# A change to a kernel

A Trainium2 kernel in Tile for eight cores. Each change is traced through the code before it is run; then its result is given, and at the end why.

## The inputs

From the reference program:

~~~python
kernel_name = 'mk_macaron_d1_jaxref_r8_e4ce5d'
~~~

The reference program's inputs, by name, type and shape, before any split over the cores:

~~~text
L0_attn_x: bfloat16 [2, 512, 256]
L0_attn_ln1_g: bfloat16 [256]
L0_attn_ln1_b: bfloat16 [256]
L0_attn_ln2_g: bfloat16 [256]
L0_attn_ln2_b: bfloat16 [256]
L0_attn_tm_decay: bfloat16 [256]
L0_attn_tm_first: bfloat16 [256]
L0_attn_tm_mk: bfloat16 [1, 1, 256]
L0_attn_tm_mv: bfloat16 [1, 1, 256]
L0_attn_tm_mr: bfloat16 [1, 1, 256]
L0_attn_Wk: bfloat16 [256, 256]
L0_attn_Wv: bfloat16 [256, 256]
L0_attn_Wr: bfloat16 [256, 256]
L0_attn_Wo: bfloat16 [256, 256]
L0_attn_cm_mk: bfloat16 [1, 1, 256]
L0_attn_cm_mr: bfloat16 [1, 1, 256]
L0_attn_Wkey: bfloat16 [1024, 256]
L0_attn_Wval: bfloat16 [256, 1024]
L0_attn_Wcr: bfloat16 [256, 256]
L0_ffn_router_w: bfloat16 [8, 256]
L0_ffn_shared_gate: bfloat16 [176, 256]
L0_ffn_shared_up: bfloat16 [176, 256]
L0_ffn_shared_down: bfloat16 [256, 176]
L0_ffn_w_gate: bfloat16 [8, 176, 256]
L0_ffn_w_up: bfloat16 [8, 176, 256]
L0_ffn_w_down: bfloat16 [8, 256, 176]
~~~

## The kernel

This version passes the check below.

~~~python
import concourse.bass as bass
from concourse import mybir
from concourse.libnrt import PhysicalAddress, get_dma_mask_from_physical, logical_to_physical_core_id
BF = mybir.dt.bfloat16
F32 = mybir.dt.float32
ALU = mybir.AluOpType
ACT = mybir.ActivationFunctionType
EPS = 1e-5
NT = 130
T1 = 129
G = 65
LN_SET = "natural_log_exp_and_others"
EXP_SET = "exp_and_others"
def input_shard_spec():
    one = (("core_a", "core_b", "hbm"), None, None)
    return {"L0_ffn_w_down": one, "L0_ffn_w_up": one}
def kernel(tc, ins, outs):
    nc = tc.nc
    out = outs[0]
    with (
        tc.sbuf_pool(name="sb", bufs=1) as sb,
        tc.tile_pool(name="pT", bufs=3, space=bass.MemoryType.PSUM) as ppT,
        tc.tile_pool(name="pG", bufs=2, space=bass.MemoryType.PSUM) as ppG,
        tc.tile_pool(name="pU", bufs=2, space=bass.MemoryType.PSUM) as ppU,
        tc.tile_pool(name="pA", bufs=1, space=bass.MemoryType.PSUM) as ppA,
    ):
        _emit(tc, nc, ins, out, sb, ppT, ppG, ppU, ppA)
def _emit(tc, nc, ins, out, sb, ppT, ppG, ppU, ppA):
    every = sb.tile([128, 8, 256], BF, name="every")
    with tc.manual_schedule():
        _compute(tc, nc, ins, every, sb, ppT, ppG, ppU, ppA)
    nc.sync.dma_start(out=out.rearrange("b t h -> (b t) h").rearrange("(r p) h -> p r h", p=128), in_=every[:])
def _compute(tc, nc, ins, every, sb, ppT, ppG, ppU, ppA):
    V, S, P, PE, SP = nc.vector, nc.scalar, nc.gpsimd, nc.tensor, nc.sync
    x_rows = ins["L0_attn_x"].rearrange("b t h -> (b t) h")
    def T(shape, name, dt=F32):
        return sb.tile(shape, dt, name=name)
    idf = T([128, 128], "idf")
    idb = T([128, 128], "idb", BF)
    wg_n = T([128, 11, 256], "wg_n", BF)
    wu_n = T([88, 2, 256], "wu_n", BF)
    wuT = T([128, 8, 16, 11, 2], "wuT", BF)
    wd_n = T([128, 2, 176], "wd_n", BF)
    wdT = T([128, 11, 256], "wdT", BF)
    sg_n = T([88, 2, 256], "sg_n", BF)
    su_n = T([88, 2, 256], "su_n", BF)
    sd_n = T([128, 2, 176], "sd_n", BF)
    xn = T([G, 2, 256], "xn", BF)
    hm = T([128, 3], "hm")
    rw_n = T([8, 256], "rw_n", BF)
    wg_dr = ins["L0_ffn_w_gate"].rearrange("e i h -> (e i) h").rearrange("(p n) h -> p n h", n=11)
    pid = SP.partition_id()
    S.preload_act_table_set(LN_SET)
    P.memset(idf[:], 1.0)
    P.affine_select(out=idf[:], in_=idf[:], pattern=[[-1, 128]], compare_op=ALU.is_equal, fill=0.0, base=0, channel_multiplier=1)
    V.memset(every[:], 0.0)
    gather = tc.collective(replica_groups=[list(range(8))], shared_outs=[wuT[:], wdT[:], every[:]], sems=3)
    cc = gather.__enter__()
    P.dma_start(out=rw_n[:], in_=ins["L0_ffn_router_w"][:])
    P.dma_start(out=wg_n[:, 3:7], in_=wg_dr[:, 3:7])
    P.dma_start(out=sg_n[:], in_=ins["L0_ffn_shared_gate"].rearrange("(p n) h -> p n h", n=2))
    P.dma_start(out=su_n[:], in_=ins["L0_ffn_shared_up"].rearrange("(p n) h -> p n h", n=2))
    S.dma_start(out=wu_n[:], in_=ins["L0_ffn_w_up"].rearrange("o (k p) h -> p (o k) h", k=2))
    S.dma_start(out=wd_n[:], in_=ins["L0_ffn_w_down"].rearrange("e (p c) i -> p (e c) i", c=2))
    S.dma_start(out=wg_n[:, 0:3], in_=wg_dr[:, 0:3])
    SP.dma_start(out=xn[2:G, 0, :], in_=x_rows[bass.ds(pid * 128, 63), :])
    SP.dma_start(out=xn[0:2, 0, :], in_=x_rows[bass.ds((pid * 128 + 1022) % 1024, 2), :])
    SP.dma_start(out=xn[:, 1, :], in_=x_rows[bass.ds(pid * 128 + 63, 65), :])
    SP.dma_start(out=wg_n[:, 7:11], in_=wg_dr[:, 7:11])
    SP.dma_start(out=sd_n[:], in_=ins["L0_ffn_shared_down"].rearrange("(p c) i -> p c i", c=2))
    PN = ["ln1_g", "ln1_b", "ln2_g", "ln2_b", "tm_mk", "tm_mv", "tm_mr", "cm_mk", "cm_mr"]
    NP = len(PN)
    pr = T([NP, 256], "pr", BF)
    for i, k in enumerate(PN):
        a = ins["L0_attn_" + k]
        SP.dma_start(out=pr[i : i + 1, :], in_=a.rearrange("a b h -> (a b) h") if len(a.shape) == 3 else a[:].unsqueeze(0))
    tfr = T([1, 256], "tfr", BF)
    SP.dma_start(out=tfr[:], in_=ins["L0_attn_tm_first"][:].unsqueeze(0))
    sq_n, sqT = {}, {}
    for k in ("Wk", "Wr", "Wv", "Wo", "Wcr"):
        sq_n[k] = T([128, 2, 256], "n_" + k, BF)
        sqT[k] = T([128, 2, 128, 2], k + "T", BF)
    key_n = T([128, 8, 256], "key_n", BF)
    val_n = T([128, 2, 1024], "val_n", BF)
    for k in ("Wk", "Wr", "Wv", "Wo"):
        SP.dma_start(out=sq_n[k][:], in_=ins["L0_attn_" + k].rearrange("(p c) h -> p c h", c=2))
    SP.dma_start(out=key_n[:], in_=ins["L0_attn_Wkey"].rearrange("(p n) h -> p n h", n=8))
    SP.dma_start(out=sq_n["Wcr"][:], in_=ins["L0_attn_Wcr"].rearrange("(p c) h -> p c h", c=2))
    SP.dma_start(out=val_n[:], in_=ins["L0_attn_Wval"].rearrange("(p c) i -> p c i", c=2))
    wz = T([128, 256], "wz", BF)
    V.memset(wz[:], 0.0)
    epsc = T([128, 2], "epsc")
    V.memset(epsc[:, 0:1], EPS)
    V.memset(epsc[:, 1:2], EPS * EPS)
    ones = T([128, 128], "ones", BF)
    V.memset(ones[:], 1.0 / 256)
    one_r = T([1, T1], "one_r", BF)
    V.memset(one_r[:], 1.0)
    V.tensor_copy(out=idb[:], in_=idf[:])
    hmt = T([128, 8, 3], "hmt")
    V.memset(hmt[:], 1.0)
    V.memset(hmt[:, 0::4, 0], 0.0)
    V.memset(hmt[0:2, 0::4, 1], 0.0)
    vpid = V.partition_id()
    V.tensor_copy(out=hm[:].unsqueeze(1), in_=hmt[:, bass.ds(vpid, 1), :])
    def keep_warm(k, pool=ppT, tag="T"):
        w = pool.tile([128, 256], F32, name="warm", tag=tag)
        for i in range(k):
            PE.matmul(w[:], lhsT=wz[:, 0:128], rhs=wz[:], start=True, stop=True)
    def evac(eng, dst, src, scale=None):
        if eng is V:
            if scale is None:
                V.tensor_copy(out=dst, in_=src)
            else:
                V.tensor_scalar(out=dst, in0=src, scalar1=scale, scalar2=None, op0=ALU.mult)
        else:
            S.activation(out=dst, in_=src, func=ACT.Copy, scale=1.0 if scale is None else scale)
    wgT = T([128, 11, 128, 2], "wgT", BF)
    wuo = T([128, 176, 2], "wuo", BF)
    sT = T([128, 4, 88, 2], "sT", BF)
    sdT = T([88, 2, 2, 128], "sdT", BF)
    wdo = T([128, 2, 2, 88], "wdo", BF)
    wds = T([88, 2, 256], "wds", BF)
    keyT = T([128, 8, 128, 2], "keyT", BF)
    valT = T([128, 4, 2, 128, 2], "valT", BF)
    def words(ap):
        return ap.bitcast(F32)
    def t_w(nats, dst, eng, rows=128, pool=ppT, tag="T"):
        ps = pool.tile([128, 4, 128], F32, name="psW", tag=tag)
        for i, nat in enumerate(nats):
            PE.transpose(out=ps[:, i, 0:rows], in_=nat, identity=idf[0:rows, 0:rows])
        return lambda: evac(eng, dst, ps[:, 0 : len(nats), 0:rows])
    def flat(a):
        return words(a.rearrange("p n q c -> p n (q c)"))
    def t_gu(nat, dst, n0, n1, eng):
        return t_w([words(nat[:, n, :]) for n in range(n0, n1)], flat(dst[:, n0:n1]), eng)
    def t_sh(eng):
        return t_w([words(nat[:, n, :]) for nat in (sg_n, su_n) for n in range(2)], flat(sT[:]), eng, 88)
    def t_down():
        for c in range(2):
            V.tensor_copy(out=wdo[:, c].rearrange("p k (j n) -> p k j n", n=11), in_=wd_n[:, c].rearrange("p (j k n) -> p k j n", k=2, n=11))
        ps = ppG.tile([88, 2, 256], BF, name="psD", tag="G")
        for k in range(2):
            for c in range(2):
                PE.transpose(out=ps[:, k, c * 128 : (c + 1) * 128], in_=wdo[:, c, k, :], identity=idb[:])
        S.activation(out=wds[:], in_=ps[:], func=ACT.Copy, scale=0.25)
    def t_up():
        ps = ppA.tile([128, 2, 88], F32, name="psU", tag="a0")
        for k in range(2):
            PE.transpose(out=ps[:, k, :], in_=words(wu_n[:, k, :]), identity=idf[0:88, 0:88])
        S.activation(out=words(wuo[:].rearrange("p i c -> p (i c)")), in_=ps[:].rearrange("p k i -> p (k i)"), func=ACT.Copy)
    def send_up():
        inc = cc.remote_dma_broadcast_einops(wuT[:].rearrange("p e j n c -> p e (j n c)"), wuo[:].rearrange("p i c -> p (i c)"), remote_sem=cc.sems[1], repeat="R p f -> S p R f")
        cc.wait_inc(cc.sems[1], inc, acquire=[wuT[:]])
    def send_down():
        inc = 0
        for k in range(2):
            inc += cc.remote_dma_broadcast_einops(wdT[k::2], wds[:, k, :], remote_sem=cc.sems[0], repeat="R (j n) f -> S (R j) n f", sizes={"n": 11})
        cc.wait_inc(cc.sems[0], inc, acquire=[wdT[:]])
    def t_sd(eng):
        ps = ppT.tile([128, 8, 128], BF, name="psT", tag="T")
        for n in range(2):
            for c in range(2):
                PE.transpose(out=ps[0:88, n * 2 + c, :], in_=sd_n[:, c, n::2], identity=idb[:])
        return lambda: evac(eng, sdT[:].rearrange("p n c q -> p (n c) q"), ps[0:88, 0:4, :], scale=0.25)
    def down_w(n):
        return wdT[:, n, :] if n < 11 else sdT[:, n - 11].rearrange("p c q -> p (c q)")
    def t_sq(k, eng):
        return t_w([words(sq_n[k][:, n, :]) for n in range(2)], flat(sqT[k][:]), eng)
    def t_key(h, eng):
        return t_w([words(key_n[:, n, :]) for n in range(h * 4, h * 4 + 4)], flat(keyT[:, h * 4 : h * 4 + 4]), eng)
    def t_val(h, eng):
        nats = [words(val_n[:, c, :])[:, m::4] for m in (2 * h, 2 * h + 1) for c in range(2)]
        return t_w(nats, flat(valT[:, 2 * h : 2 * h + 2].rearrange("p m c q e -> p (m c) q e")), eng)
    hid1 = T([128, 13, NT], "hid1", BF)
    hid2 = T([128, 13, 128], "hid2", BF)
    tnh = T([128, 13, NT], "tnh", BF)
    class Hidden:
        def __init__(self, n0, n1, z, t, hid):
            self.n0, self.n1, self.z, self.t, self.hid = n0, n1, z, t, hid
            self.p = 88 if n0 >= 11 else 128
        def w(self, up, n):
            if n >= 11:
                return sT[:, 2 * up + n - 11]
            if up:
                return wuT[:, :, :, n, :].rearrange("p e j c -> p (e j) c")
            return wgT[:, n]
        def mm(self, up):
            pool, tag = (ppU, "U") if up else (ppG, "G")
            ps = pool.tile([128, 512 // self.t, self.t], F32, name="up" if up else "gp", tag=tag)
            for n in range(self.n0, self.n1):
                for c in range(2):
                    PE.matmul(ps[0 : self.p, n - self.n0, :], lhsT=self.w(up, n)[:, :, c], rhs=self.z(c), start=(n == self.n0 and c == 0), stop=(n == self.n1 - 1 and c == 1), skip_group_check=True)
            return ps[0 : self.p, 0 : self.n1 - self.n0, :]
        def gate(self):
            self.g = self.mm(0)
        def up(self):
            self.u = self.mm(1)
        def tanh(self):
            self.th = tnh[0 : self.p, self.n0 : self.n1, 0 : self.t]
            S.activation(out=self.th, in_=self.g, func=ACT.Tanh, scale=0.5)
        def glu(self):
            self.hd = self.hid[0 : self.p, self.n0 : self.n1, :]
            V.scalar_tensor_tensor(out=self.hd, in0=self.th, scalar=1.0, in1=self.u, op0=ALU.add, op1=ALU.mult)
        def comb(self, cc, eng):
            eng.tensor_tensor(out=self.hd, in0=self.hd, in1=cc.unsqueeze(1).to_broadcast([128, self.n1 - self.n0, self.t]), op=ALU.mult)
    st = T([G, 2, 6], "st")
    mv = T([G, 2, 2], "mv")
    l0 = T([G, 2], "l0")
    r0 = T([G, 2], "r0")
    rm0 = T([G, 2], "rm0")
    m256 = T([G, 2], "m256")
    zt = T([G, 2, 256], "zt", BF)
    idm = T([G, G], "idm", BF)
    idh = T([128, 128], "idh", BF)
    id2 = T([128, 128], "id2", BF)
    rwb = T([128, 8, 2], "rwb", BF)
    xT = T([128, NT, 2], "xT", BF)
    zb1 = T([128, NT, 2], "zb1", BF)
    def t_x(nat, name):
        ps = ppA.tile([128, 2, G], F32, name=name, tag="a0")
        for g in (0, 1):
            PE.transpose(out=ps[:, g, :], in_=words(nat[:, g, :]), identity=idf[0:G, 0:G])
        return ps[:].rearrange("p g t -> p (g t)")
    keep_warm(11)
    t_up()
    send_up()
    t_down()
    send_down()
    keep_warm(3)
    xps = t_x(xn, "xps")
    for g in (0, 1):
        V.bn_stats(out=st[:, g, :], in_=xn[:, g, :])
        V.bn_aggr(out=mv[:, g, :], in_=st[:, g, :])
    e_g0 = t_gu(wg_n, wgT, 0, 3, S)
    S.activation(out=l0[:], in_=mv[:, :, 1], func=ACT.Ln, bias=epsc[0:G, 0:1])
    S.activation(out=r0[:], in_=l0[:], func=ACT.Exp, scale=-0.5)
    V.tensor_copy(out=words(xT[:].rearrange("p t c -> p (t c)")), in_=xps)
    V.tensor_scalar(out=m256[:], in0=mv[:, :, 0], scalar1=-256.0, scalar2=None, op0=ALU.mult)
    e_g0()
    S.preload_act_table_set(EXP_SET)
    rps = ppU.tile([128, 8], F32, name="rps", tag="U")
    PE.transpose(out=rps[:], in_=words(rw_n[:]), identity=idf[0:8, 0:8])
    e_g1 = t_gu(wg_n, wgT, 3, 7, V)
    V.tensor_tensor(out=rm0[:], in0=r0[:], in1=hm[0:G, 1:3], op=ALU.mult)
    for g in (0, 1):
        V.tensor_scalar(out=zt[:, g, :], in0=xn[:, g, :], scalar1=mv[:, g, 0:1], scalar2=rm0[:, g : g + 1], op0=ALU.subtract, op1=ALU.mult)
    V.tensor_copy(out=words(rwb[:].rearrange("p e c -> p (e c)")), in_=rps[:])
    P.tensor_scalar(out=idm[:], in0=idb[0:G, 0:G], scalar1=hm[0:G, 1:2], scalar2=None, op0=ALU.mult)
    P.tensor_scalar(out=idh[:], in0=idb[:], scalar1=0.5, scalar2=None, op0=ALU.mult)
    P.tensor_scalar(out=id2[:], in0=idb[:], scalar1=2.0, scalar2=None, op0=ALU.mult)
    keep_warm(3)
    zps = t_x(zt, "zps")
    e_g2 = t_gu(wg_n, wgT, 7, 11, S)
    e_g2()
    V.tensor_copy(out=words(zb1[:].rearrange("p t c -> p (t c)")), in_=zps)
    e_g1()
    def bcast8(a, p, gs):
        return a.to_broadcast([p, gs, 8])
    H = [Hidden(n0, n1, lambda c: zb1[:, :, c], NT, hid1) for n0, n1 in ((0, 3), (3, 6), (6, 9), (9, 11), (11, 13))]
    lc = T([G, 2, 8], "lc")
    mx = T([G, 2, 8], "mx")
    ls = T([G, 2, 8], "ls")
    sl = T([G, 2, 8], "sl")
    ex = T([G, 2, 8], "ex")
    sm = T([G, 2], "sm")
    H[0].gate()
    H[0].tanh()
    lg1 = ppU.tile([128, 3, 8], F32, name="lg1", tag="U")
    for c in range(2):
        PE.matmul(lg1[:, 2, :], lhsT=ones[:], rhs=rwb[:, :, c], start=(c == 0), stop=False, skip_group_check=True)
    for g in range(2):
        for c in range(2):
            PE.matmul(lg1[0:G, g, :], lhsT=xT[:, g * G : (g + 1) * G, c], rhs=rwb[:, :, c], start=False, stop=(g == 1 and c == 1), skip_group_check=True)
    for g in range(2):
        V.tensor_scalar(out=lc[:, g, :], in0=lg1[0:G, 2, :], scalar1=m256[:, g : g + 1], scalar2=None, op0=ALU.mult)
    V.tensor_tensor(out=lc[:], in0=lc[:], in1=lg1[0:G, 0:2, :], op=ALU.add)
    H[1].gate()
    H[1].tanh()
    for g in range(2):
        V.max(out=mx[:, g, :], in_=lc[:, g, :])
    H[0].up()
    V.tensor_tensor(out=ls[:], in0=lc[:], in1=bcast8(mx[:, :, 0:1], G, 2), op=ALU.subtract)
    V.tensor_tensor(out=sl[:], in0=lc[:], in1=bcast8(mx[:, :, 1:2], G, 2), op=ALU.is_ge)
    H[0].glu()
    H[1].up()
    for g in range(2):
        S.activation(out=ex[:, g, :], in_=ls[:, g, :], func=ACT.Exp, scale=r0[:, g : g + 1], accum_out=sm[:, g : g + 1])
    H[2].gate()
    H[2].tanh()
    H[1].glu()
    e_s = t_sh(S)
    e_s()
    V.reciprocal(out=sm[:], in_=sm[:])
    V.tensor_tensor(out=ex[:], in0=ex[:], in1=sl[:], op=ALU.mult)
    cb1 = T([G, 2, 8, 16], "cb1", BF)
    for g in range(2):
        V.tensor_scalar(out=cb1[:, g], in0=ex[:, g].unsqueeze(2).to_broadcast([G, 8, 16]), scalar1=sm[:, g : g + 1], scalar2=None, op0=ALU.mult)
    H[3].gate()
    H[3].tanh()
    H[2].up()
    c1p = ppT.tile([128, NT], F32, name="c1p", tag="T")
    for g in range(2):
        PE.matmul(c1p[:, g * G : (g + 1) * G], lhsT=cb1[:, g].rearrange("p e q -> p (e q)"), rhs=idb[0:G, 0:G], start=(g == 0), stop=(g == 1), skip_group_check=True)
    H[2].glu()
    c1 = T([128, NT], "c1", BF)
    V.tensor_copy(out=c1[:], in_=c1p[:])
    H[4].gate()
    H[4].tanh()
    H[0].comb(c1[:], P)
    H[3].up()
    e_sd = t_sd(S)
    e_sd()
    H[1].comb(c1[:], V)
    H[3].glu()
    H[4].up()
    H[2].comb(c1[:], V)
    H[3].comb(c1[:], V)
    H[4].glu()
    d1 = ppA.tile([128, 2, NT], F32, name="d1", tag="a0")
    for g in range(2):
        for c in range(2):
            PE.matmul(d1[:, c, g * G : (g + 1) * G], lhsT=xn[:, g, c::2], rhs=idm[:] if g == 0 else idb[0:G, 0:G], start=(g == 0 and c == 0), stop=False, skip_group_check=True)
    for c in range(2):
        PE.matmul(d1[:, c, :], lhsT=idh[:], rhs=zb1[:, :, c], start=False, stop=False, skip_group_check=True)
    S.preload_act_table_set(LN_SET)
    def down1(ns):
        for n in ns:
            for c in range(2):
                p = 88 if n >= 11 else 128
                PE.matmul(d1[:, c, :], lhsT=down_w(n)[:, c * 128 : (c + 1) * 128], rhs=hid1[0:p, n, :], start=False, stop=(n == 12 and c == 1), skip_group_check=True)
    down1((3, 4, 5, 0, 1, 2, 6, 7, 8, 9, 10, 11, 12))
    pf = T([128, 2, NP], "pf")
    nb = T([128, 2, 2], "nb")
    hm1 = T([128, 1], "hm1")
    def bc2(r, t):
        return r.unsqueeze(1).to_broadcast([128, 2, t])
    def mean_mm(sp, src):
        for c in range(2):
            PE.matmul(sp, lhsT=ones[:], rhs=src[:, c, :], start=(c == 0), stop=(c == 1))
    def spread(j, t, name):
        w = T([128, 2, t], name, BF)
        P.tensor_copy(out=w[:], in_=pf[:, :, j : j + 1].to_broadcast([128, 2, t]))
        return w
    def scale_shift(dg, r, i, t, k, name):
        h = T([128, 2, t], name, BF)
        hh = T([128, 2, k], name + "h")
        V.tensor_tensor(out=h[:, :, k:t], in0=dg[:, :, k:t], in1=bc2(r[:, k:t], t - k), op=ALU.mult)
        P.tensor_tensor(out=hh[:], in0=dg[:, :, 0:k], in1=bc2(r[:, 0:k], k), op=ALU.mult)
        P.tensor_tensor(out=h[:, :, 0:k], in0=hh[:], in1=nb[:, :, i : i + 1].to_broadcast([128, 2, k]), op=ALU.add)
        dh = T([128, 2, t - 1], name + "d", BF)
        V.tensor_tensor(out=dh[:], in0=h[:, :, 1:t], in1=h[:, :, 0 : t - 1], op=ALU.subtract)
        return h, dh
    def mix(dh, m, t, name, eng=V):
        u = T([128, 2, t], name, BF)
        eng.tensor_tensor(out=u[:], in0=dh[:, :, 0:t], in1=m[:, :, 0:t], op=ALU.mult)
        return u
    def proj(ps, wT, n0, nb_, src, t, start=False, stop=False):
        for hc in range(2):
            for j in range(nb_):
                PE.matmul(ps[:, j, :], lhsT=wT[:, n0 + j, :, hc], rhs=src[:, hc, 0:t], start=(start and j == 0 and hc == 0), stop=(stop and j == nb_ - 1 and hc == 1), skip_group_check=True)
    pps = ppT.tile([128, 16], F32, name="pps", tag="T")
    PE.transpose(out=pps[:, 0:NP], in_=words(pr[:]), identity=idf[0:NP, 0:NP])
    d1b = T([128, 2, NT], "d1b", BF)
    sq1 = T([128, 2, NT], "sq1", BF)
    V.tensor_copy(out=pf[:], in_=pps[:, 0:NP].bitcast(BF).rearrange("p (n c) -> p c n", c=2))
    g1t = spread(0, NT, "g1t")
    P.tensor_scalar(out=hm1[:], in0=hm[:, 0:1], scalar1=-1.0, scalar2=None, op0=ALU.add)
    for i in range(2):
        P.tensor_scalar(out=nb[:, :, i], in0=pf[:, :, 1 + 2 * i], scalar1=hm1[:, 0:1], scalar2=None, op0=ALU.mult)
    b1t = spread(1, T1, "b1t")
    mkt = spread(4, T1, "mkt")
    mrt = spread(6, T1, "mrt")
    mvt = spread(5, T1, "mvt")
    V.tensor_copy(out=d1b[:], in_=d1[:])
    V.tensor_tensor(out=sq1[:], in0=d1b[:], in1=d1b[:], op=ALU.mult)
    e_k = t_sq("Wk", S)
    e_r = t_sq("Wr", V)
    spm = ppG.tile([128, NT], F32, name="spm", tag="G")
    spq = ppU.tile([128, NT], F32, name="spq", tag="U")
    mean_mm(spm[:], d1b)
    e_k()
    e_r()
    m2 = T([128, NT], "m2")
    S.activation(out=m2[:], in_=spm[:], func=ACT.Square)
    mean_mm(spq[:], sq1)
    e_v = t_sq("Wv", S)
    e_o = t_sq("Wo", S)
    e_v()
    va = T([128, NT], "va")
    V.tensor_tensor(out=va[:], in0=spq[:], in1=m2[:], op=ALU.subtract)
    lv = T([128, 2, NT], "lv")
    rc = T([128, NT], "rc", BF)
    ry = T([128, NT], "ry")
    S.activation(out=lv[:, 0, :], in_=va[:], func=ACT.Ln, scale=1.0 + EPS, bias=epsc[:, 1:2])
    S.activation(out=rc[:], in_=lv[:, 0, :], func=ACT.Exp, scale=-0.5)
    S.activation(out=lv[:, 1, :], in_=va[:], func=ACT.Ln, bias=epsc[:, 0:1])
    S.activation(out=ry[:], in_=lv[:, 1, :], func=ACT.Exp, scale=-0.5)
    S.preload_act_table_set(EXP_SET)
    e_o()
    dc1 = T([128, 2, NT], "dc1", BF)
    dg1 = T([128, 2, NT], "dg1", BF)
    V.tensor_tensor(out=dc1[:], in0=d1b[:], in1=bc2(spm[:], NT), op=ALU.subtract)
    V.tensor_tensor(out=dg1[:], in0=dc1[:], in1=g1t[:], op=ALU.mult)
    kp = ppG.tile([128, 2, T1], F32, name="kp", tag="G")
    rp = ppU.tile([128, 2, T1], F32, name="rp", tag="U")
    vp = ppG.tile([128, 2, T1], F32, name="vp", tag="G")
    for j in range(2):
        PE.matmul(kp[:, j, :], lhsT=tfr[0:1, j::2], rhs=one_r[:], start=(j == 0), stop=False, skip_group_check=True)
    proj(kp, sqT["Wk"], 0, 2, b1t, T1)
    proj(rp, sqT["Wr"], 0, 2, b1t, T1, start=True)
    proj(vp, sqT["Wv"], 0, 2, b1t, T1, start=True)
    h1, dh1 = scale_shift(dg1, rc, 0, NT, 2, "h1")
    keep_warm(2)
    proj(kp, sqT["Wk"], 0, 2, h1, T1)
    proj(rp, sqT["Wr"], 0, 2, h1, T1)
    uk = mix(dh1, mkt, T1, "uk")
    uv = mix(dh1, mvt, T1, "uv", P)
    ur = mix(dh1, mrt, T1, "ur")
    proj(kp, sqT["Wk"], 0, 2, uk, T1, stop=True)
    proj(rp, sqT["Wr"], 0, 2, ur, T1, stop=True)
    proj(vp, sqT["Wv"], 0, 2, h1, T1)
    proj(vp, sqT["Wv"], 0, 2, uv, T1, stop=True)
    nm = T([128, 2, T1], "nm")
    V.tensor_scalar(out=nm[:], in0=kp[:], scalar1=1e38, scalar2=0.0, op0=ALU.add, op1=ALU.min)
    e2 = T([128, 2, T1], "e2", BF)
    e2r = T([128, 2, T1], "e2r", BF)
    ev = T([128, 2, T1], "ev", BF)
    tr = T([128, 2, T1], "tr")
    S.activation(out=tr[:], in_=rp[:], func=ACT.Tanh, scale=0.5)
    S.activation(out=e2[:], in_=nm[:], func=ACT.Exp)
    S.activation(out=e2r[:], in_=nm[:], func=ACT.Exp, scale=-1.0)
    e_key0 = t_key(0, S)
    e_key0()
    S.preload_act_table_set(LN_SET)
    y = T([128, 2, T1], "y", BF)
    P.tensor_tensor(out=y[:], in0=dc1[:, :, 1:NT], in1=bc2(ry[:, 1:NT], T1), op=ALU.mult)
    g2t = spread(2, T1, "g2t")
    b2t = spread(3, T1, "b2t")
    mxt = spread(7, 128, "mxt")
    mct = spread(8, 128, "mct")
    qv = T([128, 2, T1], "qv", BF)
    V.scalar_tensor_tensor(out=qv[:], in0=tr[:], scalar=1.0, in1=vp[:], op0=ALU.add, op1=ALU.mult)
    V.tensor_tensor(out=ev[:], in0=qv[:], in1=e2[:], op=ALU.mult)
    s1 = T([128, 2, T1], "s1", BF)
    V.tensor_tensor(out=s1[:], in0=ev[:], in1=e2r[:], op=ALU.mult)
    e_key1 = t_key(1, V)
    d2 = ppU.tile([128, 2, T1], F32, name="d2", tag="U")
    for c in range(2):
        PE.matmul(d2[:, c, :], lhsT=id2[:], rhs=y[:, c, :], start=(c == 0), stop=False, skip_group_check=True)
    keep_warm(2)
    for c in range(2):
        for ci in range(2):
            PE.matmul(d2[:, c, :], lhsT=sqT["Wo"][:, c, :, ci], rhs=s1[:, ci, :], start=False, stop=(c == 1 and ci == 1), skip_group_check=True)
    e_key1()
    d2b = T([128, 2, T1], "d2b", BF)
    sq2 = T([128, 2, T1], "sq2", BF)
    V.tensor_scalar(out=d2b[:], in0=d2[:], scalar1=0.5, scalar2=None, op0=ALU.mult)
    V.tensor_tensor(out=sq2[:], in0=d2b[:], in1=d2b[:], op=ALU.mult)
    spm2 = ppG.tile([128, T1], F32, name="spm2", tag="G")
    spq2 = ppU.tile([128, T1], F32, name="spq2", tag="U")
    e_cr = t_sq("Wcr", V)
    keep_warm(2)
    mean_mm(spm2[:], d2b)
    m22 = T([128, T1], "m22")
    S.activation(out=m22[:], in_=spm2[:], func=ACT.Square)
    mean_mm(spq2[:], sq2)
    e_cr()
    va2 = T([128, T1], "va2")
    r2 = T([128, T1], "r2", BF)
    V.tensor_tensor(out=va2[:], in0=spq2[:], in1=m22[:], op=ALU.subtract)
    S.activation(out=va2[:], in_=va2[:], func=ACT.Ln, bias=epsc[:, 0:1])
    S.activation(out=r2[:], in_=va2[:], func=ACT.Exp, scale=-0.5)
    S.preload_act_table_set(EXP_SET)
    dc2 = T([128, 2, T1], "dc2", BF)
    dg2 = T([128, 2, T1], "dg2", BF)
    V.tensor_tensor(out=dc2[:], in0=d2b[:], in1=bc2(spm2[:], T1), op=ALU.subtract)
    V.tensor_tensor(out=dg2[:], in0=dc2[:], in1=g2t[:], op=ALU.mult)
    rs = ppA.tile([128, 256], F32, name="rs", tag="a0")
    for c in range(2):
        for i, (b, o) in enumerate(((d1b, 2), (d2b, 1))):
            PE.matmul(rs[:, c * 128 : (c + 1) * 128], lhsT=b[:, c, o : o + 128], rhs=idb[:], start=(c == 0 and i == 0), stop=(c == 1 and i == 1), skip_group_check=True)
    e_val0 = t_val(0, S)
    e_val1 = t_val(1, V)
    KG = ((0, 4), (4, 6), (6, 8))
    kkp = [p.tile([128, 4, 128], F32, name="kkp", tag=t) for p, t in ((ppG, "G"), (ppT, "T"), (ppG, "G"))]
    crp = ppU.tile([128, 256], F32, name="crp", tag="U")
    def proj_cr(src, start=False, stop=False):
        for hc in range(2):
            PE.matmul(crp[:], lhsT=src[:, hc, 0:128], rhs=sqT["Wcr"][:, :, :, hc].rearrange("p n q -> p (n q)"), start=(start and hc == 0), stop=(stop and hc == 1))
    for (n0, n1), ps in zip(KG, kkp):
        proj(ps, keyT, n0, n1 - n0, b2t, 128, start=True)
    proj_cr(b2t, start=True)
    h2, dh2 = scale_shift(dg2, r2, 1, T1, 1, "h2")
    e_val0()
    ukk = mix(dh2, mxt, 128, "ukk")
    ucr = mix(dh2, mct, 128, "ucr", P)
    e_val1()
    kk = T([128, 8, 128], "kk", BF)
    tk = T([128, 8, 128], "tk", BF)
    proj(kkp[0], keyT, 0, 4, h2, 128)
    proj(kkp[1], keyT, 4, 2, h2, 128)
    proj(kkp[0], keyT, 0, 4, ukk, 128, stop=True)
    proj(kkp[2], keyT, 6, 2, h2, 128)
    proj(kkp[1], keyT, 4, 2, ukk, 128, stop=True)
    proj(kkp[2], keyT, 6, 2, ukk, 128, stop=True)
    proj_cr(h2)
    proj_cr(ucr, stop=True)
    for (n0, n1), ps in zip(KG, kkp):
        S.activation(out=tk[:, n0:n1], in_=ps[:, 0 : n1 - n0], func=ACT.Tanh, scale=0.5)
    tcr = T([128, 256], "tcr")
    S.activation(out=tcr[:], in_=crp[:], func=ACT.Tanh, scale=0.5)
    S.preload_act_table_set(LN_SET)
    kvp = ppU.tile([128, 256], F32, name="kvp", tag="U")
    for (n0, n1), ps in zip(KG, kkp):
        V.scalar_tensor_tensor(out=kk[:, n0:n1], in0=tk[:, n0:n1], scalar=1.0, in1=ps[:, 0 : n1 - n0], op0=ALU.add, op1=ALU.mult)
        for n in range(n0, n1):
            PE.matmul(kvp[:], lhsT=kk[:, n, :], rhs=valT[:, n // 2, :, :, n % 2].rearrange("p c q -> p (c q)"), start=(n == 0), stop=(n == 7))
    skv = T([128, 256], "skv")
    x3 = T([128, 256], "x3")
    st3 = T([128, 2, 6], "st3")
    mv3 = T([128, 2], "mv3")
    hs = [slice(0, 128), slice(128, 256)]
    for q in hs:
        V.scalar_tensor_tensor(out=skv[:, q], in0=tcr[:, q], scalar=1.0, in1=kvp[:, q], op0=ALU.add, op1=ALU.mult)
    for q in hs:
        V.scalar_tensor_tensor(out=x3[:, q], in0=skv[:, q], scalar=0.25, in1=rs[:, q], op0=ALU.mult, op1=ALU.add)
    keep_warm(20)
    for i, q in enumerate(hs):
        V.bn_stats(out=st3[:, i, :], in_=x3[:, q])
    V.bn_aggr(out=mv3[:], in_=st3[:].rearrange("p a b -> p (a b)"))
    l3 = T([128, 1], "l3")
    r3 = T([128, 1], "r3")
    S.activation(out=l3[:], in_=mv3[:, 1:2], func=ACT.Ln, bias=epsc[:, 0:1])
    S.activation(out=r3[:], in_=l3[:], func=ACT.Exp, scale=-0.5)
    S.preload_act_table_set(EXP_SET)
    z3 = T([128, 256], "z3", BF)
    V.tensor_scalar(out=z3[:], in0=x3[:], scalar1=mv3[:, 0:1], scalar2=r3[:, 0:1], op0=ALU.subtract, op1=ALU.mult)
    zp3 = ppT.tile([128, 2, 128], BF, name="zp3", tag="T")
    for c in range(2):
        PE.transpose(out=zp3[:, c, :], in_=z3[:, c * 128 : (c + 1) * 128], identity=idb[:])
    z3T = T([128, 2, 128], "z3T", BF)
    V.tensor_copy(out=z3T[:], in_=zp3[:])
    hz = T([128, 256], "hz")
    xz = T([128, 256], "xz")
    P.tensor_scalar(out=hz[:], in0=z3[:], scalar1=0.5, scalar2=None, op0=ALU.mult)
    P.tensor_tensor(out=xz[:], in0=hz[:], in1=x3[:], op=ALU.add)
    H = [Hidden(n0, n1, lambda c: z3T[:, c, :], 128, hid2) for n0, n1 in ((0, 4), (4, 8), (8, 11), (11, 13))]
    op = ppA.tile([128, 256], F32, name="op", tag="a0")
    def down2(ns):
        for n in ns:
            p = 88 if n >= 11 else 128
            PE.matmul(op[:], lhsT=hid2[0:p, n, :], rhs=down_w(n), start=(n == 4), stop=(n == 12))
    lg2 = ppT.tile([128, 8], F32, name="lg2", tag="T")
    for c in range(2):
        PE.matmul(lg2[:], lhsT=z3T[:, c, :], rhs=rwb[:, :, c], start=(c == 0), stop=(c == 1))
    H[0].gate()
    H[0].up()
    mx2 = T([128, 8], "mx2")
    nb2 = T([128, 1], "nb2")
    sl2 = T([128, 8], "sl2")
    ex2 = T([128, 8], "ex2")
    sm2 = T([128, 1], "sm2")
    V.max(out=mx2[:], in_=lg2[:])
    V.tensor_scalar(out=nb2[:], in0=mx2[:, 0:1], scalar1=-1.0, scalar2=None, op0=ALU.mult)
    V.tensor_scalar(out=sl2[:], in0=lg2[:], scalar1=mx2[:, 1:2], scalar2=None, op0=ALU.is_ge)
    H[0].tanh()
    S.activation(out=ex2[:], in_=lg2[:], func=ACT.Exp, bias=nb2[:, 0:1], accum_out=sm2[:, 0:1])
    H[1].gate()
    H[1].up()
    H[0].glu()
    V.reciprocal(out=sm2[:], in_=sm2[:])
    V.scalar_tensor_tensor(out=ex2[:], in0=ex2[:], scalar=sm2[:, 0:1], in1=sl2[:], op0=ALU.mult, op1=ALU.mult)
    cb2 = T([128, 8, 16], "cb2", BF)
    V.tensor_copy(out=cb2[:], in_=ex2[:].unsqueeze(2).to_broadcast([128, 8, 16]))
    H[1].tanh()
    c2p = ppT.tile([128, 128], F32, name="c2p", tag="T")
    c2 = T([128, 128], "c2", BF)
    H[2].gate()
    PE.matmul(c2p[:], lhsT=cb2[:].rearrange("p e q -> p (e q)"), rhs=idb[:], start=True, stop=True)
    H[1].glu()
    S.copy(out=c2[:], in_=c2p[:])
    H[2].tanh()
    H[0].comb(c2[:], P)
    H[2].up()
    H[3].gate()
    H[3].tanh()
    H[1].comb(c2[:], V)
    H[2].glu()
    H[3].up()
    H[2].comb(c2[:], V)
    H[3].glu()
    down2((4, 5, 6, 7))
    down2((0, 1, 2, 3))
    down2((8, 9, 10))
    down2((11, 12))
    mine = T([128, 256], "mine", BF)
    V.tensor_tensor(out=mine[:].rearrange("p (q c) -> p c q", c=2), in0=op[:].rearrange("p (c q) -> p c q", c=2), in1=xz[:].rearrange("p (c q) -> p c q", c=2), op=ALU.add)
    for arm in tc.SwitchCoreId([mybir.EngineType.Pool]):
        rank = arm.logical % 8
        node = arm.node_id_4
        chip = [logical_to_physical_core_id(arm.logical - rank + r, node, trn_type="TRN2") for r in range(8)]
        masks = [get_dma_mask_from_physical(core, chip[0]) for core in chip]
        to = PhysicalAddress.from_phys(chip[0], node_id=node)
        cc.remote_dma(every[:, rank, :], mine[:], remote_sem=cc.sems[2], pid=to.pnc, routing_id=to.rid, dma_engine_mask=masks[rank])
        if rank == 0:
            cc.wait_inc(cc.sems[2], sum(bin(m).count("1") for m in masks), acquire=[every[:]])
    gather.__exit__(None, None, None)
~~~

## The check

Each version is built for the chip and then run in the instruction-level simulator with its race detector on. The run must end, and the outputs must be finite and agree with the reference within bounds. A version can fail by a data race, a semaphore race, a deadlock, NaN or inf, wrong values, a read of memory that it has not written, or a refusal by the build. The simulator fills memory that was never written with NaN and refuses most reads of bytes that still belong to an earlier tile. Tile gives a tile its slot at its first write; tiles of one tag take their slots in the order in which the code first writes them, while other ready work may be reordered; a deadlock over slots is found when the kernel is built. The race detector takes semaphore waits and drains, with what follows from them, as order. Queue order serves between TensorE's matmuls and transposes, except in the row-tile case below; on another engine it does not order a compute instruction's write after an earlier compute instruction's read, whatever the distance. It also counts as data races, when nothing orders them, two engines on one PSUM bank and 32-partition quadrant, reads included; two matmuls from different row tiles of one tiling mode into one bank and quadrant; and two Pool instructions in which different Q7 cores both read or both write the same 16 partitions, the cores being counted from each operand's start partition. A wait on an engine's compute instruction covers its earlier compute instructions. Most reads of SBUF or PSUM bytes last written under another tensor's name are refused, padding included.

## Change 1, to the kernel above

~~~diff
--- before.py
+++ after.py
@@ -26,11 +26,10 @@
     ):
         _emit(tc, nc, ins, out, sb, ppT, ppG, ppU, ppA)
 def _emit(tc, nc, ins, out, sb, ppT, ppG, ppU, ppA):
-    every = sb.tile([128, 8, 256], BF, name="every")
+    every = [sb.tile(s, BF, name=f"every{i}")[:] for i, s in enumerate(([128, 4, 256], [64, 4, 256], [64, 4, 256]))]
     with tc.manual_schedule():
-        _compute(tc, nc, ins, every, sb, ppT, ppG, ppU, ppA)
-    nc.sync.dma_start(out=out.rearrange("b t h -> (b t) h").rearrange("(r p) h -> p r h", p=128), in_=every[:])
-def _compute(tc, nc, ins, every, sb, ppT, ppG, ppU, ppA):
+        _compute(tc, nc, ins, out, every, sb, ppT, ppG, ppU, ppA)
+def _compute(tc, nc, ins, out, every, sb, ppT, ppG, ppU, ppA):
     V, S, P, PE, SP = nc.vector, nc.scalar, nc.gpsimd, nc.tensor, nc.sync
     x_rows = ins["L0_attn_x"].rearrange("b t h -> (b t) h")
     def T(shape, name, dt=F32):
@@ -53,8 +52,7 @@
     S.preload_act_table_set(LN_SET)
     P.memset(idf[:], 1.0)
     P.affine_select(out=idf[:], in_=idf[:], pattern=[[-1, 128]], compare_op=ALU.is_equal, fill=0.0, base=0, channel_multiplier=1)
-    V.memset(every[:], 0.0)
-    gather = tc.collective(replica_groups=[list(range(8))], shared_outs=[wuT[:], wdT[:], every[:]], sems=3)
+    gather = tc.collective(replica_groups=[list(range(8))], shared_outs=[wuT[:], wdT[:], *every], sems=5)
     cc = gather.__enter__()
     P.dma_start(out=rw_n[:], in_=ins["L0_ffn_router_w"][:])
     P.dma_start(out=wg_n[:, 3:7], in_=wg_dr[:, 3:7])
@@ -596,13 +594,21 @@
     down2((11, 12))
     mine = T([128, 256], "mine", BF)
     V.tensor_tensor(out=mine[:].rearrange("p (q c) -> p c q", c=2), in0=op[:].rearrange("p (c q) -> p c q", c=2), in1=xz[:].rearrange("p (c q) -> p c q", c=2), op=ALU.add)
-    for arm in tc.SwitchCoreId([mybir.EngineType.Pool]):
+    for arm in tc.SwitchCoreId([mybir.EngineType.Pool, mybir.EngineType.SP, mybir.EngineType.Activation]):
         rank = arm.logical % 8
         node = arm.node_id_4
         chip = [logical_to_physical_core_id(arm.logical - rank + r, node, trn_type="TRN2") for r in range(8)]
         masks = [get_dma_mask_from_physical(core, chip[0]) for core in chip]
         to = PhysicalAddress.from_phys(chip[0], node_id=node)
-        cc.remote_dma(every[:, rank, :], mine[:], remote_sem=cc.sems[2], pid=to.pnc, routing_id=to.rid, dma_engine_mask=masks[rank])
+        near = rank < 4
+        for k in (0,) if near else (1, 2):
+            rows = mine[:] if near else mine[64 * (k - 1) : 64 * k]
+            cc.remote_dma(every[k][:, rank % 4, :], rows, remote_sem=cc.sems[2 + k], pid=to.pnc, routing_id=to.rid, dma_engine_mask=masks[rank])
         if rank == 0:
-            cc.wait_inc(cc.sems[2], sum(bin(m).count("1") for m in masks), acquire=[every[:]])
+            for k, senders in enumerate((masks[0:4], masks[4:8], masks[4:8])):
+                cc.wait_inc(cc.sems[2 + k], sum(bin(m).count("1") for m in senders), acquire=[every[k]])
+            rows = out.rearrange("b t h -> (b t) h").rearrange("(r p) h -> p r h", p=128)
+            SP.dma_start(out=rows[:, 0:4], in_=every[0])
+            S.dma_start(out=rows[0:64, 4:8], in_=every[1])
+            SP.dma_start(out=rows[64:128, 4:8], in_=every[2])
     gather.__exit__(None, None, None)
~~~

### Trace

1. The hunks, in the diff's order.
 - `_emit`: one `every` [128, 8, 256] BF becomes a list of three APs, `every0` [128, 4, 256], `every1` [64, 4, 256] and `every2` [64, 4, 256]. The output DMA after `manual_schedule` goes, and `out` is passed to `_compute`.
 - Setup: `V.memset(every[:], 0.0)` goes. `shared_outs` lists the three `every` buffers beside `wuT` and `wdT`, and `sems` goes from 3 to 5.
 - Tail: `SwitchCoreId` covers Pool, SP and Activation. Ranks 0-3 send one DMA into `every[0]`; ranks 4-7 send two, into `every[1]` and `every[2]`, on `cc.sems[2]`, `[3]` and `[4]`. Rank 0 waits three times and issues three output DMAs on SP and ACT.

2. Allocation. Bytes per partition were 8*256*2 = 4096. They are now 3 * 4*256*2 = 6144, because a 64-partition tile still reserves its bytes on all partitions. The growth is 2 KiB. The large tiles (`wg_n`, `wuT`, `wdT`, `wgT` at 5632 each, and `key_n`, `val_n`, `keyT`, `valT` at 4096 each) are a small part of the roughly 208 KiB that the Trainium skill (SBUF) gives as usable. Could the three tiles share one slot, being made in one comprehension? Each has its own `name=f"every{i}"`, the way `T` gives every other tile its name in this pool, so they are separate.

3. The list elements are already APs, from `[:]` in the comprehension. `*every` hands three APs over, matching `wuT[:]`. `every[k][:, rank % 4, :]` indexes an AP, and `acquire=[every[k]]` takes a list of one AP. The types agree.

4. Does the removed memset leave a read of unwritten bytes? The only remaining reads of the `every` tiles are the three output DMAs in rank 0's arm. Writers for `every0`: ranks 0, 1, 2, 3 at index `rank % 4` = 0, 1, 2, 3, all 128 partitions, 256 columns each. Writers for `every1`: ranks 4 to 7 at indices 0 to 3, 64 partitions. The same holds for `every2`. Every byte of the three has one writer on core 0. The old reader on ranks 1-7, which needed the zeros, is deleted with the memset. A shared buffer without a local first write also appears as `wuT` and `wdT`: both are filled only by remote broadcasts and acquired by `cc.wait_inc`, then read by matmuls. Closed for SBUF.

5. Shapes. Rank 0: `near` is true, so k = 0, and `rows = mine[:]`, [128, 256], goes into `every[0][:, 0, :]`, [128, 256]. Rank 3: index 3. Rank 4: k = 1 takes `mine[0:64]` and k = 2 takes `mine[64:128]`, each [64, 256], into index 0 of [64, 4, 256]. Rank 7: index 3. The second copy moves partitions 64-127 to partitions 0-63. DMA addresses its two sides by separate patterns, each with partitions in dim 0, so no lane tie applies.

6. Semaphore counts. Could a wait pass early or never? Semaphore 2 receives one DMA from each of ranks 0-3, with masks 0-3; the wait is the sum of bits over `masks[0:4]`. Semaphore 3 receives the k = 1 DMA of ranks 4-7, and semaphore 4 the k = 2 DMA; each wait is over `masks[4:8]`. The old code had one DMA per rank adding its mask's bit count to one semaphore, over all eight. The new sums are that partitioned by sender. The transfer is now 64 partitions in two cases; would fewer engines post? The bit count is the factor the old total used for 128 partitions, so the partition count likely causes no smaller split. The highest index is 4 with `sems=5`. Each semaphore is met only at its full total, so no partial sum from another transfer can satisfy it. Closed.

7. Does the output DMA see the landed data? Within rank 0's arm the code order is three `cc.wait_inc(..., acquire=[every[k]])`, then `SP.dma_start(... in_=every[0])`, `S.dma_start(... in_=every[1])` and `SP.dma_start(... in_=every[2])`. The wait counts as access to its acquired buffer. The old kernel relied on that across engines: its wait was in a switch listing only Pool, and the SP output DMA came later. `wuT` likewise is acquired and then read by TensorE. Tile derives the cross-engine semaphore from those accesses. The new point is that reader and wait share an arm, and the switch now lists SP and Activation, the engines that issue those reads. An engine used in an arm without being listed would be a fault; both are listed. How a switch balances ticks in arms that issue nothing there is not in the printed lines, and they show no contradiction.

8. `mine` is written by V before the switch and read by one or two DMAs on each core; two concurrent reads do not conflict, and nothing writes `mine` later. Both sends of ranks 4-7 have disjoint destinations. Writes from different ranks into one buffer go to different indices.

9. Output addressing. `rows` is (p, r, h) over 1024 rows: `rows[:, 0:4]` is [128, 4, 256], `rows[0:64, 4:8]` and `rows[64:128, 4:8]` are [64, 4, 256]. Partition p of rank r maps to row r*128 + p. `every2` partition q holds `mine` partition 64 + q, and it is stored to p = 64 + q. The three regions are disjoint and cover everything, so the two queues cannot race on DRAM. The DMAs are plain BF copies, legal on SP and ACT queues.

10. Ranks 1-7 no longer write `out`. Could an unwritten output count? Formerly those cores stored zeros, which could not equal a reference if their copies were compared, so rank 0's copy must carry the result. A check that also demanded finite values from the other copies could fail here; the printed lines do not show one.

11. Deadlock. Rank 0's Pool issues its own send before waiting, and other ranks wait on nothing from rank 0's output. SP and ACT wait only on Pool. `gather.__exit__` follows the arms. No cycle forms.

12. Weighing. No certain fault was found. The riskiest accesses are the SP and ACT reads of the `every` tiles inside the arm, closed by `acquire=[every[k]]` with full per-buffer counts. The residual doubts are the multi-engine switch and the unwritten `out` on ranks 1-7. The forecast is a pass.

Verdict before the run: it passes the check (chance of passing: 72 in 100).

### Result

The version passed the check.

## Why change 1 passed

A near version read memory that it had not written, or went out of bounds:

~~~text
concourse.bass_interp.WorkerFailure: Worker process crashed during simulation: 2 (exit code 1), 3 (exit code 1), 4 (exit code 1), 5 (exit code 1), 6 (exit code 1), 7 (exit code 1), 8 (exit code 1)
Worker 2 raised RuntimeError: Attempt to read data for sbuf tensor every0_109 (id: 6) accessed memory that's uninitialized
(The other workers' errors are in this exception's `raised`, and on stderr.)
~~~

From that version to this one:

~~~diff
--- before.py
+++ after.py
@@ -29,10 +29,6 @@
     every = [sb.tile(s, BF, name=f"every{i}")[:] for i, s in enumerate(([128, 4, 256], [64, 4, 256], [64, 4, 256]))]
     with tc.manual_schedule():
-        _compute(tc, nc, ins, every, sb, ppT, ppG, ppU, ppA)
-    rows = out.rearrange("b t h -> (b t) h").rearrange("(r p) h -> p r h", p=128)
-    nc.sync.dma_start(out=rows[:, 0:4], in_=every[0])
-    nc.scalar.dma_start(out=rows[0:64, 4:8], in_=every[1])
-    nc.sync.dma_start(out=rows[64:128, 4:8], in_=every[2])
-def _compute(tc, nc, ins, every, sb, ppT, ppG, ppU, ppA):
+        _compute(tc, nc, ins, out, every, sb, ppT, ppG, ppU, ppA)
+def _compute(tc, nc, ins, out, every, sb, ppT, ppG, ppU, ppA):
     V, S, P, PE, SP = nc.vector, nc.scalar, nc.gpsimd, nc.tensor, nc.sync
     x_rows = ins["L0_attn_x"].rearrange("b t h -> (b t) h")
@@ -599,5 +595,5 @@
     mine = T([128, 256], "mine", BF)
     V.tensor_tensor(out=mine[:].rearrange("p (q c) -> p c q", c=2), in0=op[:].rearrange("p (c q) -> p c q", c=2), in1=xz[:].rearrange("p (c q) -> p c q", c=2), op=ALU.add)
-    for arm in tc.SwitchCoreId([mybir.EngineType.Pool]):
+    for arm in tc.SwitchCoreId([mybir.EngineType.Pool, mybir.EngineType.SP, mybir.EngineType.Activation]):
         rank = arm.logical % 8
         node = arm.node_id_4
@@ -612,3 +608,7 @@
             for k, senders in enumerate((masks[0:4], masks[4:8], masks[4:8])):
                 cc.wait_inc(cc.sems[2 + k], sum(bin(m).count("1") for m in senders), acquire=[every[k]])
+            rows = out.rearrange("b t h -> (b t) h").rearrange("(r p) h -> p r h", p=128)
+            SP.dma_start(out=rows[:, 0:4], in_=every[0])
+            S.dma_start(out=rows[0:64, 4:8], in_=every[1])
+            SP.dma_start(out=rows[64:128, 4:8], in_=every[2])
     gather.__exit__(None, None, None)
~~~

The easiest place to break was the output read on ranks 1-7. Every send targets `chip[0]`, so only rank 0's `every` tiles are filled, and the `V.memset(every[:], 0.0)` that once gave the others zeros is gone. The line that keeps it right is `if rank == 0:`, under which all three output DMAs now stand.

The near version issued those reads after `manual_schedule`, on every core. Seven workers, 2 to 8, crashed, and worker 2's message names uninitialized data in `every0_109`. The one worker not listed is likely rank 0. In the kernel before the change the same kind of read was protected by the memset. The deciding rule comes from the message and the check: a DMA's read of SBUF bytes never written is refused.

On rank 0, `cc.wait_inc` holds no engine. `acquire=[every[k]]` makes the later reads of each tile wait for its own count. Four ranks fill `every0` at indices 0 to 3; ranks 4-7 fill the other two at the same indices. Each of semaphores 2, 3 and 4 is announced with its own senders' mask bits, so every byte is written before its DMA reads it. The simulator run passed; a chip run is not run.

The trace in hindsight. The forecast was right, and step 4 decided it: the old readers on ranks 1-7 are "deleted with the memset".

Step 11 is false: "SP and ACT wait only on Pool" and "Rank 0's Pool issues its own send before waiting". The declared waits hold no engine; the SP and ACT DMAs wait on the semaphore counts themselves. No cycle forms, so the conclusion stands.

Step 7 guesses that "An engine used in an arm without being listed would be a fault"; no run shows it. It also rests on how a switch balances ticks, which the printed lines do not show. Its mechanism is false too: "Tile derives the cross-engine semaphore from those accesses" takes the wait for a Pool access that SP and ACT must follow, while the declaration executes nothing and each read in the arm waits for the count announced there. Step 6 guesses at how the 64-partition split bears on the count.

The pass settles, for the simulator, the doubts over the three-engine switch, the mask-bit counts and the unwritten `out` on ranks 1-7.

To carry over. When a memset of a gather buffer is removed, check on every core which reads of it remain: if only one rank receives the data, no other rank may read the buffer without a write of its own; reads that stand in the receiving rank's arm, after a wait that acquires the buffer at the full count of its senders, are right if the sends fill every byte read.
